# A change to a kernel

A Trainium2 kernel in Tile. Each change is traced through the code before it is run; then its result is given, and at the end why.

## The inputs

From the reference program:

~~~python
kernel_name = 'mk_seq_preln_d1_jaxref_r4_762ed8'
~~~

The reference program's inputs, by name, type and shape:

~~~text
L0_attn_x: float32 [8, 512, 256]
L0_attn_fWin: float32 [256, 1160]
L0_attn_fconvw: float32 [4, 1, 640]
L0_attn_fconvb: float32 [640]
L0_attn_fdtb: float32 [8]
L0_attn_fAlog: float32 [8]
L0_attn_fD: float32 [8]
L0_attn_fnormw: float32 [512]
L0_attn_fWout: float32 [512, 256]
L0_attn_bWin: float32 [256, 1160]
L0_attn_bconvw: float32 [4, 1, 640]
L0_attn_bconvb: float32 [640]
L0_attn_bdtb: float32 [8]
L0_attn_bAlog: float32 [8]
L0_attn_bD: float32 [8]
L0_attn_bnormw: float32 [512]
L0_attn_bWout: float32 [512, 256]
L0_attn_Wo: float32 [512, 256]
L0_attn_bo: float32 [256]
L0_ffn_W: float32 [256, 256]
L0_ffn_b: float32 [256]
L0_ffn_V_r: float32 [256, 32]
L0_ffn_C: float32 [256, 32]
~~~

## The kernel

This version passes the check below.

~~~python
from contextlib import ExitStack
import concourse.bass as bass
import concourse.tile as tile
from concourse import mybir
from concourse.masks import make_identity
from concourse._compat import with_exitstack
F32 = mybir.dt.float32
AF = mybir.ActivationFunctionType
ALU = mybir.AluOpType
PSUM = bass.MemoryType.PSUM
DRAM = bass.MemoryType.DRAM
P = 128
NB, L, DM = 8, 512, 256
NC = L // P
DI = 512
NS = 64
NH, HD = 8, 64
NK = DM // P
NBLK = DI // P
DPROJ = 2 * DI + 2 * NS + NH
XBC0, DT0 = DI, 2 * DI + 2 * NS
NSG = 2
R = 32
EPS = 1e-5
LOG1P_TERMS = 9
@with_exitstack
def tile_bimamba_ffn(
    ctx: ExitStack,
    tc: tile.TileContext,
    x: bass.AP,
    win: bass.AP,
    conv: bass.AP,
    heads: bass.AP,
    normw: bass.AP,
    wout_t: bass.AP,
    wo: bass.AP,
    bo: bass.AP,
    w_t: bass.AP,
    b_ffn: bass.AP,
    v_t: bass.AP,
    c_t: bass.AP,
    out: bass.AP,
):
    nc = tc.nc
    traced = nc.cur_bb.bb.instructions
    pinned = {"upto": len(traced)}
    def pin():
        for i in traced[pinned["upto"]:]:
            if i.engine in pinned:
                tc.add_manual_dep(
                    i, pinned[i.engine].name,
                    mybir.DependencyInfo(mybir.DependencyClass.NoSync, mybir.DependencyReason.DATA),
                    reason="order",
                )
            pinned[i.engine] = i
        pinned["upto"] = len(traced)
    pe, dve, act, pool, sp = nc.tensor, nc.vector, nc.scalar, nc.gpsimd, nc.sync
    const = ctx.enter_context(tc.tile_pool(name="const", bufs=1))
    dram = ctx.enter_context(tc.tile_pool(name="dram", bufs=2, space=DRAM))
    p_seed = ctx.enter_context(tc.tile_pool(name="p_seed", bufs=1, space=PSUM))
    p_proj = ctx.enter_context(tc.tile_pool(name="p_proj", bufs=3, space=PSUM))
    p_tr = ctx.enter_context(tc.tile_pool(name="p_tr", bufs=2, space=PSUM))
    p_y = ctx.enter_context(tc.tile_pool(name="p_y", bufs=2, space=PSUM))
    xin = ctx.enter_context(tc.tile_pool(name="xin", bufs=2))
    seqp = ctx.enter_context(tc.tile_pool(name="seq", bufs=2))
    small = ctx.enter_context(tc.tile_pool(name="small", bufs=2))
    convp = ctx.enter_context(tc.tile_pool(name="conv", bufs=2))
    chp = ctx.enter_context(tc.tile_pool(name="chunk", bufs=2))
    outp = ctx.enter_context(tc.tile_pool(name="outp", bufs=2))
    def ps(p, shape, name):
        return p.tile(shape, F32, name=name, tag=p.name)
    xt = {}
    def load(b, chunks=1):
        xt[b] = xin.tile([P, NC, DM], F32, name=f"x_{b}", tag="x")
        for c in range(0, NC, NC // chunks):
            cs = slice(c, c + NC // chunks)
            sp.dma_start(out=xt[b][:, cs], in_=x[b].rearrange("(c p) d -> p c d", p=P)[:, cs])
    win_sb = const.tile([P, 2, NK, DT0], F32, name="win_sb")
    wdt = const.tile([P, NK, 184], F32, name="wdt")
    conv_sb = const.tile([P, 2, NBLK + 1, 5], F32, name="conv_sb")
    normw_sb = const.tile([P, 2, NBLK], F32, name="normw_sb")
    bo_sb = const.tile([P, DM], F32, name="bo_sb")
    bf_sb = const.tile([P, DM], F32, name="bf_sb")
    dcol = const.tile([P, 2, NBLK], F32, name="dcol")
    dtb_col = const.tile([P, 1], F32, name="dtb_col")
    a_col = const.tile([P, 1], F32, name="a_col")
    def load_win(d, cols):
        sp.dma_start(out=win_sb[:, d, :, cols], in_=win[d].rearrange("(k p) n -> p k n", p=P)[:, :, cols])
    load(0, NC)
    for d in range(2):
        act.dma_start(out=conv_sb[:, d], in_=conv[d].rearrange("(k p) j -> p k j", p=P))
    load_win(0, slice(XBC0, DT0))
    load(1)
    load_win(1, slice(XBC0, DT0))
    pool.memset(wdt, 0.0)
    for d in range(2):
        act.dma_start(
            out=wdt[:, :, 56 + 64 * d:64 + 64 * d],
            in_=win[d].rearrange("(k p) n -> p k n", p=P)[:, :, DT0:DT0 + NH],
        )
        rows = slice(d * 64, (d + 1) * 64)
        for to, j in ((dtb_col, 0), (a_col, 1)):
            act.dma_start(
                out=to[rows, :], in_=heads[j, d].unsqueeze(0).unsqueeze(2).to_broadcast([NC * NSG, NH, 1])
            )
    for d in range(2):
        load_win(d, slice(0, XBC0))
    for d in range(2):
        sp.dma_start(out=normw_sb[:, d], in_=normw[d].rearrange("(k p) -> p k", p=P))
        for two in range(2):
            sp.dma_start(
                out=dcol[two * HD:(two + 1) * HD, d, :],
                in_=heads[2, d].rearrange("(k two) -> two k", two=2)[two:two + 1, :].to_broadcast([HD, NBLK]),
            )
    ident = const.tile([P, P], F32, name="ident")
    make_identity(nc, ident)
    seed = p_seed.tile([P, NC * P], F32, name="seed")
    ones = const.tile([P, 1], F32, name="ones")
    pool.memset(ones, 1.0)
    zeros = const.tile([P, P], F32, name="zeros")
    pool.memset(zeros, 0.0)
    neghalf = const.tile([P, NC], F32, name="neghalf")
    pool.memset(neghalf, -0.5)
    samed = const.tile([P, P], F32, name="samed")
    pool.memset(samed, 0.0)
    pool.memset(samed[:64, :64], 1.0)
    pool.memset(samed[64:, 64:], 1.0)
    fold = const.tile([P, 64], F32, name="fold")
    pool.tensor_tensor(fold, ident[:, :64], ident[:, 64:], ALU.add)
    cbd = []
    for i in range(2):
        cbd.append(const.tile([P, NC, 2, P], F32, name=f"cbd{i}"))
        pool.memset(cbd[i], 0.0)
    wy = const.tile([P, 2, NBLK, DM], F32, name="wy")
    wf = const.tile([P, NK, DM], F32, name="wf")
    staged = {}
    def load_weights():
        for d in range(2):
            wot = chp.tile([P, NK, DI], F32, name=f"wot{d}", tag="lam", bufs=6)
            sp.dma_start(out=wot, in_=wout_t[d].rearrange("(k p) n -> p k n", p=P))
            wo_sb = chp.tile([P, NK, DM], F32, name=f"wo_sb{d}", tag="yg", bufs=12)
            sp.dma_start(out=wo_sb, in_=wo[d * DM:(d + 1) * DM].rearrange("(k p) n -> p k n", p=P))
            staged[d] = wot, wo_sb
        wt_sb = chp.tile([P, NK, DM], F32, name="wt_sb", tag="yg", bufs=12)
        sp.dma_start(out=wt_sb, in_=w_t.rearrange("(k p) n -> p k n", p=P))
        vt_sb = outp.tile([R, DM], F32, name="vt_sb", tag="xh2")
        sp.dma_start(out=vt_sb, in_=v_t)
        ct_sb = outp.tile([R, DM], F32, name="ct_sb", tag="xh2")
        sp.dma_start(out=ct_sb, in_=c_t)
        staged["ffn"] = wt_sb, vt_sb, ct_sb
        sp.dma_start(out=bo_sb, in_=bo.to_broadcast([P, DM]))
        sp.dma_start(out=bf_sb, in_=b_ffn.to_broadcast([P, DM]))
    def prepare_wy(d):
        wot, wo_sb = staged[d]
        for blk in range(NBLK):
            pw = ps(p_y, [P, DM], f"pwy_{d}_{blk}")
            for k in range(NK):
                pe.matmul(
                    pw, lhsT=wot[:, k, blk * P:(blk + 1) * P], rhs=wo_sb[:, k, :],
                    start=(k == 0), stop=(k == NK - 1),
                )
            act.activation(wy[:, d, blk, :], pw, AF.Copy, scale=normw_sb[:, d, blk:blk + 1])
    def prepare_wf():
        wt_sb, vt_sb, ct_sb = staged["ffn"]
        for k in range(NK):
            pw = ps(p_y, [P, DM], f"pwf_{k}")
            pe.matmul(pw, lhsT=vt_sb[:, k * P:(k + 1) * P], rhs=ct_sb, start=True, stop=True)
            dve.tensor_tensor(wf[:, k, :], pw, wt_sb[:, k, :], ALU.add)
    def statistics(src, n, name, only=None, mv=None):
        if mv is None:
            mv = small.tile([P, n, 2], F32, name=f"{name}_mv", tag=f"mv{n}")
        for c in range(n) if only is None else only:
            st = small.tile([P, 6], F32, name=f"{name}_st{c}", tag="st", bufs=4)
            dve.bn_stats(st, src[:, c, :])
            dve.bn_aggr(mv[:, c, :], st)
        return mv
    def scales(mv, n, name):
        rs = small.tile([P, n], F32, name=f"{name}_rs", tag=f"lnrs{n}")
        nm = small.tile([P, n], F32, name=f"{name}_nm", tag=f"lnnm{n}")
        pool.tensor_scalar(rs, mv[:, :, 1], 1.0, EPS, ALU.mult, ALU.add)
        pool.tensor_tensor(rs, rs, neghalf[:, :n], ALU.pow)
        pool.tensor_tensor(nm, mv[:, :, 0], rs, ALU.mult)
        pool.tensor_scalar(nm, nm, -1.0, None, ALU.mult)
        return rs, nm
    seq = {b: {} for b in range(NB)}
    def stats1(b, c0):
        seq[b]["mv"] = statistics(xt[b], NC, f"ln1_{b}", range(c0, c0 + 2), seq[b].get("mv"))
    def scales1(b):
        seq[b]["rsnm"] = scales(seq[b].pop("mv"), NC, f"ln1_{b}")
    def norm1(b):
        rs, nm = seq[b].pop("rsnm")
        for c in range(NC):
            act.activation(
                xt[b][:, c, :], xt[b][:, c, :], AF.Identity, bias=nm[:, c:c + 1], scale=rs[:, c:c + 1]
            )
    def turn1(b, k):
        if k == 0:
            seq[b]["xhT"] = seqp.tile([P, NK, L], F32, name=f"xhT_{b}", tag="xhT", bufs=3)
        pt = ps(p_tr, [P, L], f"pxh_{b}_{k}")
        for c in range(NC):
            pe.transpose(pt[:, c * P:(c + 1) * P], xt[b][:, c, k * P:(k + 1) * P], ident)
        act.copy(seq[b]["xhT"][:, k, :], pt)
        if k == NK - 1:
            xt.pop(b)
    def sm(name, b0, shape=(P, P), bufs=1):
        return small.tile(list(shape), F32, name=f"{name}_{b0}", tag=name, bufs=bufs)
    F, W = slice(0, 64), slice(64, P)
    def steps_v(b0):
        pd = ps(p_tr, [P, P], f"pdt_{b0}")
        n = 0
        for i in range(NSG):
            for c in range(NC):
                w0 = 56 - (c * NSG + i) * NH
                for k in range(NK):
                    pe.matmul(
                        pd, lhsT=wdt[:, k, w0:w0 + P], rhs=seq[b0 + i]["xhT"][:, k, c * P:(c + 1) * P],
                        start=(n == 0), stop=(n == NSG * NC * NK - 1),
                    )
                    n += 1
        v = sm("v", b0)
        act.activation(v, pd, AF.Identity, bias=dtb_col[:, 0:1])
        return v
    class Steps:
        def __init__(self, b0, v):
            self.b0, self.v = b0, v
            self.r, self.dt, self.dec, self.wl = (sm(k, b0) for k in ("r", "dt", "dec", "wl"))
        def begin(m):
            pzu = ps(p_tr, [P, 2, P], f"pzu_{m.b0}")
            m.z, m.u = pzu[:, 0, :], pzu[:, 1, :]
            act.activation(m.u, m.v, AF.Abs)
            act.activation(m.u, m.u, AF.Exp, scale=-1.0)
        def ratio(m):
            dve.tensor_scalar(m.z, m.u, 2.0, None, ALU.add)
            dve.reciprocal(m.r, m.z)
            dve.tensor_tensor(m.z, m.u, m.r, ALU.mult)
            act.activation(m.u, m.z, AF.Square)
        def series(m):
            pol, u = m.r, m.u
            dve.tensor_scalar(pol, u, 1.0 / (2 * LOG1P_TERMS - 1), None, ALU.mult)
            for j in range(LOG1P_TERMS - 2, 0, -1):
                dve.scalar_tensor_tensor(pol, pol, 1.0 / (2 * j + 1), u, ALU.add, ALU.mult)
            dve.scalar_tensor_tensor(pol, pol, 1.0, m.z, ALU.add, ALU.mult)
            dve.tensor_scalar(u, m.v, 0.0, None, ALU.max)
            dve.scalar_tensor_tensor(m.dt, pol, 2.0, u, ALU.mult, ALU.add)
            dve.tensor_scalar(u, m.dt, a_col[:, 0:1], -1e30, ALU.mult, ALU.max)
            act.activation(u, u, AF.Exp)
            m.da = m.v
            act.copy(m.da, u)
        def decays(m):
            dec, wl, da, u = m.dec, m.wl, m.da, m.u
            dve.memset(wl[F, P - 1:P], 1.0)
            dve.memset(wl[W, 0:1], 1.0)
            dve.tensor_tensor_scan(wl[F, P - 2::-1], u[F, P - 1:0:-1], zeros[F, 1:], 1.0, ALU.mult, ALU.add)
            dve.tensor_tensor_scan(wl[W, 1:], u[W, :P - 1], zeros[W, 1:], 1.0, ALU.mult, ALU.add)
            dve.memset(da[F, 0:1], 0.0)
            dve.memset(da[W, P - 1:P], 0.0)
            dve.tensor_tensor_scan(dec[F], u[F], zeros[F], 1.0, ALU.mult, ALU.add)
            dve.tensor_tensor_scan(dec[W, ::-1], u[W, ::-1], zeros[W], 1.0, ALU.mult, ALU.add)
            g = {"rows": (m.dt, wl, dec)}
            g["dat"] = dram.tile([P, P], F32, name=f"dat_{m.b0}", tag="dat")
            g["dec"] = dram.tile([P, P], F32, name=f"dec_{m.b0}", tag="dec")
            sp.dma_start(out=g["dat"], in_=da)
            sp.dma_start(out=g["dec"], in_=dec)
            for i in range(NSG):
                seq[m.b0 + i]["g"], seq[m.b0 + i]["i"] = g, i
        def weigh(m):
            pool.tensor_tensor(m.wl, m.wl, m.dt, ALU.mult)
    def steps_by_token(b0):
        g = seq[b0]["g"]
        dt, wl, dec = g.pop("rows")
        pt = ps(p_tr, [P, 2, P], f"pdw_{b0}")
        pe.transpose(pt[:, 0, :], dt, ident)
        pe.transpose(pt[:, 1, :], wl, ident)
        g["dw"] = sm("dw", b0, (P, 2, P), bufs=2)
        act.copy(g["dw"], pt)
        last = sm("last", b0, (P, 64))
        act.activation(last[F], fold[F], AF.Copy, scale=dec[F, P - 1:P])
        act.activation(last[W], fold[W], AF.Copy, scale=dec[W, 0:1])
        pt = ps(p_tr, [P, NC, NSG * NH], f"ptot_{b0}")
        pe.matmul(pt.rearrange("p c j -> p (c j)"), lhsT=samed, rhs=last, start=True, stop=True)
        g["tot"] = sm("tot", b0, (P, NC, NSG * NH), bufs=2)
        act.copy(g["tot"][F], pt[F])
        act.copy(g["tot"][W], pt[W, ::-1, :])
    class Block:
        def __init__(self, b, d, blk):
            self.b, self.d, self.blk, self.s = b, d, blk, seq[b]
        def project(self):
            b, d, blk, s = self.b, self.d, self.blk, self.s
            if ("xc", d) not in s and blk < NBLK:
                s["xc", d] = seqp.tile([P, NBLK, L], F32, name=f"xc_{b}_{d}", tag="xc", bufs=4)
            c0 = XBC0 + blk * P
            pp = self.pp = ps(p_proj, [P, L], f"pp_{b}_{d}_{blk}")
            for k in range(NK):
                pe.matmul(
                    pp, lhsT=win_sb[:, d, k, c0:c0 + P], rhs=s["xhT"][:, k, :],
                    start=(k == 0), stop=(k == NK - 1),
                )
            if blk == NBLK:
                self.acc = convp.tile([P, L], F32, name=f"acc_{b}_{d}", tag="acc")
            else:
                self.acc = s["xc", d][:, blk, :]
            self.w = conv_sb[:, d, blk, :]
        def tap(self):
            act.activation(self.acc, self.pp, AF.Identity, bias=self.w[:, 4:5], scale=self.w[:, 3:4])
        def convolve(self):
            for j in range(1, 4):
                to, of = slice(j, L), slice(0, L - j)
                if self.d:
                    to, of = of, to
                dve.scalar_tensor_tensor(
                    self.acc[:, to], self.pp[:, of], self.w[:, 3 - j:4 - j], self.acc[:, to],
                    ALU.mult, ALU.add,
                )
        def silu(self):
            b, d, s = self.b, self.d, self.s
            if self.blk < NBLK:
                act.activation(self.acc, self.acc, AF.Silu)
                return
            if "bb" not in s:
                s["bb"] = seqp.tile([P, NC, P], F32, name=f"bb_{b}", tag="bb")
                s["cc"] = seqp.tile([P, NC, P], F32, name=f"cc_{b}", tag="cc")
            bs, cs = slice(0, NS), slice(NS, P)
            for to, rows in ((s["bb"], bs), (cbd[b % 2][:, :, d, :], cs), (s["cc"], cs)):
                half = to[d * NS:(d + 1) * NS]
                act.activation(
                    half if d == 0 else half[:, ::-1, :],
                    self.acc[rows, :].rearrange("p (c t) -> p c t", c=NC), AF.Silu,
                )
    def tokenwise_b(b):
        s = seq[b]
        pt = ps(p_tr, [P, NC, P], f"pbn_{b}")
        for c in range(NC - 1):
            pe.transpose(pt[:, c, :], s["bb"][:, c, :], ident)
        s["bn"] = seqp.tile([P, NC - 1, P], F32, name=f"bn_{b}", tag="bn")
        act.copy(s["bn"], pt[:, :NC - 1, :])
    def hb(ap):
        return ap.rearrange("p (h e) -> p h e", h=NH)
    class Pair:
        def __init__(self, b, c):
            self.b, self.c, self.s = b, c, seq[b]
            self.cn = (c, NC - 1 - c)
            self.tcol = [slice(n * P, (n + 1) * P) for n in self.cn]
            self.name = f"{b}_{c}"
            self.r0 = [d * 64 + (n * NSG + self.s["i"]) * NH for d, n in enumerate(self.cn)]
            self.xdt, self.xw = {}, {}
        def tile(self, tag, shape, bufs=2, d=""):
            return chp.tile(list(shape), F32, name=f"{tag}_{self.name}_{d}", tag=tag, bufs=bufs)
        def fetch(m):
            m.lam = [m.tile("lam", (P, NH, P), 6, d) for d in range(2)]
            for d in range(2):
                sp.dma_start(out=m.lam[d].rearrange("p h t -> p (h t)"), in_=m.spread("dat", d, P))
        def fetch_dec(m):
            if m.c:
                m.dec = m.tile("dec", (P, NH, P))
                for d in range(2):
                    sp.dma_start(
                        out=m.dec[d * NS:(d + 1) * NS].rearrange("p h t -> p (h t)"),
                        in_=m.spread("dec", d, NS),
                    )
        def spread(m, key, d, rows):
            of = m.s["g"][key][m.r0[d]:m.r0[d] + NH, :]
            return of.rearrange("h t -> (h t)").unsqueeze(0).to_broadcast([rows, NH * P])
        def scale_c(m):
            if m.c:
                pool.tensor_tensor(
                    m.dec, m.dec, m.s["cc"][:, m.c, :].unsqueeze(1).to_broadcast([P, NH, P]), ALU.mult
                )
        def scan(m, d):
            for a in range(2):
                lam = m.lam[d].rearrange("p (a h) t -> p a (h t)", a=2)[:, a, :]
                sd = seed
                if d:
                    lam, sd = lam[:, ::-1], seed[:, ::-1]
                dve.tensor_tensor_scan(lam, lam, sd, 0.0, ALU.mult, ALU.add)
        def turn(m, d):
            pt = ps(p_tr, [P, DI], f"pxs_{m.name}_{d}")
            for blk in range(NBLK):
                pe.transpose(pt[:, blk * P:(blk + 1) * P], m.s["xc", d][:, blk, m.tcol[d]], ident)
            m.xw[d] = m.tile("xs", (P, DI), 4, d)
            act.copy(m.xw[d], pt)
        def scale_x(m, d):
            dw = m.s["g"]["dw"]
            cols = slice(m.r0[d], m.r0[d] + NH)
            m.xdt[d] = m.tile("xdt", (P, DI), 4, d)
            for j, to in ((0, m.xdt[d]), (1, m.xw[d])):
                if j == 0 or m.c < NC - 1:
                    pool.tensor_tensor(
                        hb(to), hb(m.xw[d]), dw[:, j, cols].unsqueeze(2).to_broadcast([P, NH, HD]), ALU.mult
                    )
        def cb(m):
            m.pcb = ps(p_tr, [P, 2, P], f"cb_{m.name}")
            pe.matmul(
                m.pcb.rearrange("p d t -> p (d t)"), lhsT=m.s["bb"][:, m.c, :],
                rhs=cbd[m.b % 2][:, m.c].rearrange("p d t -> p (d t)"), start=True, stop=True,
            )
        def mix(m, d):
            dve.tensor_tensor(
                m.lam[d], m.lam[d], m.pcb[:, d, :].unsqueeze(1).to_broadcast([P, NH, P]), ALU.mult
            )
        def skip(m, d):
            yg = m.s["yg", d, m.cn[d]] = m.tile("yg", (P, NBLK, P), 12, d)
            for blk in range(NBLK):
                act.activation(
                    yg[:, blk, :], m.s["xc", d][:, blk, m.tcol[d]], AF.Copy, scale=dcol[:, d, blk:blk + 1]
                )
        def gate(m, d):
            if d == 0:
                m.sz = m.tile("sz", (P, 2, NBLK, P))
            pz = ps(p_proj, [P, NBLK, P], f"pz_{m.name}_{d}")
            for blk in range(NBLK):
                for k in range(NK):
                    pe.matmul(
                        pz[:, blk, :], lhsT=win_sb[:, d, k, blk * P:(blk + 1) * P],
                        rhs=m.s["xhT"][:, k, m.tcol[d]], start=(k == 0), stop=(k == NK - 1),
                    )
            m.pz = pz
        def gate_silu(m, d):
            act.activation(m.sz[:, d], m.pz, AF.Silu)
        def decay_state(m):
            if 0 < m.c < NC - 1:
                tot = m.s["g"]["tot"][:, m.c, m.s["i"] * NH:(m.s["i"] + 1) * NH]
                m.h_new = m.tile("h", (P, DI))
                pool.tensor_tensor(
                    hb(m.h_new), hb(m.s["h"]), tot.unsqueeze(2).to_broadcast([P, NH, HD]), ALU.mult
                )
        def outputs(m):
            m.py = [ps(p_y, [P, NBLK, P], f"py_{m.name}_{d}") for d in range(2)]
            def add(d, h, lhsT, rhs, first, last):
                blk, two = divmod(h, 2)
                pe.matmul(
                    m.py[d][two * HD:(two + 1) * HD, blk, :], lhsT=lhsT, rhs=rhs, start=first, stop=last,
                    skip_group_check=True,
                )
            order = [(d, 2 * blk + two) for blk in range(NBLK) for d in range(2) for two in range(2)]
            if m.c:
                for d, h in order:
                    rows = slice(d * NS, (d + 1) * NS)
                    add(d, h, m.s["h"][rows, h * HD:(h + 1) * HD], m.dec[rows, h, :], h < 2, False)
            for d in range(2):
                for h in range(NH):
                    add(d, h, m.xdt[d][:, h * HD:(h + 1) * HD], m.lam[d][:, h, :], m.c == 0 and h < 2, h >= NH - 2)
        def add_state(m):
            if m.c == NC - 1:
                return
            pst = ps(p_proj, [P, DI], f"pst_{m.name}")
            for d in range(2):
                rows = slice(d * NS, (d + 1) * NS)
                pe.matmul(pst[rows, :], lhsT=m.s["bn"][:, m.c, rows], rhs=m.xw[d], start=True, stop=True)
            if m.c == 0:
                m.h_new = m.tile("h", (P, DI))
                act.copy(m.h_new, pst)
            else:
                dve.tensor_tensor(m.h_new, m.h_new, pst, ALU.add)
            m.s["h"] = m.h_new
        def evict(m, d):
            yg = m.s["yg", d, m.cn[d]]
            dve.tensor_tensor(yg, m.py[d], yg, ALU.add)
        def times_gate(m, d):
            yg = m.s["yg", d, m.cn[d]]
            pool.tensor_tensor(yg, yg, m.sz[:, d], ALU.mult)
        def square(m, d):
            act.activation(m.sz[:, d], m.s["yg", d, m.cn[d]], AF.Square)
        def norm_sum(m):
            m.ss = ps(p_tr, [P, 2], f"ss_{m.name}")
            for d in range(2):
                pe.matmul(m.ss[:, d:d + 1], lhsT=m.sz[:, d, 0, :], rhs=ones, start=True, stop=True)
        def norm_mean(m):
            m.rs = small.tile([P, 2], F32, name=f"rms_{m.name}", tag="rms", bufs=8)
            dve.tensor_scalar(m.rs, m.ss, 1.0 / DI, EPS, ALU.mult, ALU.add)
        def norm_power(m):
            pool.tensor_tensor(m.rs, m.rs, neghalf[:, :2], ALU.pow)
            for d in range(2):
                m.s["rs", d, m.cn[d]] = m.rs[:, d:d + 1]
        def presum(m):
            sq = m.sz
            pool.tensor_tensor(sq[:, :, :2], sq[:, :, :2], sq[:, :, 2:], ALU.add)
            pool.tensor_tensor(sq[:, :, 0], sq[:, :, 0], sq[:, :, 1], ALU.add)
    class Tail:
        def __init__(self, b, c):
            self.b, self.c, self.s, self.name = b, c, seq[b], f"{b}_{c}"
            self.rows = slice(c * P, (c + 1) * P)
        def load(t):
            t.x1 = outp.tile([P, 1, DM], F32, name=f"x1_{t.name}", tag="x1", bufs=4)
            sp.dma_start(out=t.x1[:, 0, :], in_=x[t.b, t.rows, :])
        def bias1(t):
            pool.tensor_tensor(t.x1[:, 0, :], t.x1[:, 0, :], bo_sb, ALU.add)
        def project(t):
            t.pm = ps(p_proj if t.b == NB - 1 else p_y, [P, 2, DM], f"pm_{t.name}")
            for d in range(2):
                yg = t.s.pop(("yg", d, t.c))
                for blk in range(NBLK):
                    pe.matmul(
                        t.pm[:, d, :], lhsT=yg[:, blk, :], rhs=wy[:, d, blk, :],
                        start=(blk == 0), stop=(blk == NBLK - 1),
                    )
        def residual(t):
            for d in range(2):
                dve.scalar_tensor_tensor(
                    t.x1[:, 0, :], t.pm[:, d, :], t.s["rs", d, t.c], t.x1[:, 0, :], ALU.mult, ALU.add
                )
            t.mv = statistics(t.x1, 1, f"ln2_{t.name}")
        def scales(t):
            t.rs, t.nm = scales(t.mv, 1, f"ln2_{t.name}")
        def norm2(t):
            t.xh = outp.tile([P, DM], F32, name=f"xh2_{t.name}", tag="xh2")
            act.activation(t.xh, t.x1[:, 0, :], AF.Identity, bias=t.nm, scale=t.rs)
        def bias2(t):
            pool.tensor_tensor(t.x1[:, 0, :], t.x1[:, 0, :], bf_sb, ALU.add)
        def turn(t):
            pt = ps(p_tr, [P, NK, P], f"pxt_{t.name}")
            for k in range(NK):
                pe.transpose(pt[:, k, :], t.xh[:, k * P:(k + 1) * P], ident)
            t.xT = outp.tile([P, NK, P], F32, name=f"xT_{t.name}", tag="xT")
            act.copy(t.xT, pt)
        def ffn(t):
            t.pf = ps(p_y, [P, DM], f"pf_{t.name}")
            for k in range(NK):
                pe.matmul(t.pf, lhsT=t.xT[:, k, :], rhs=wf[:, k, :], start=(k == 0), stop=(k == NK - 1))
        def add_ffn(t):
            dve.tensor_tensor(t.x1[:, 0, :], t.pf, t.x1[:, 0, :], ALU.add)
        def store(t):
            sp.dma_start(out=out[t.b, t.rows, :], in_=t.x1[:, 0, :])
    blocks = [(d, blk) for blk in [NBLK, *range(NBLK)] for d in range(2)]
    first = {key: Block(0, *key) for key in blocks}
    xh = xt[0]
    halves = []
    for c0 in range(0, NC, 2):
        mv = statistics(xh[:, c0:c0 + 2], 2, f"ln1_0_{c0}")
        halves.append(scales(mv, 2, f"ln1_0_{c0}"))
    for half, (rs, nm) in enumerate(halves):
        c = 2 * half
        act.activation(xh[:, c, :], xh[:, c, :], AF.Identity, bias=nm[:, 0:1], scale=rs[:, 0:1])
        c += 1
        dve.tensor_scalar(xh[:, c, :], xh[:, c, :], rs[:, 1:2], nm[:, 1:2], ALU.mult, ALU.add)
    seq[0]["xhT"] = seqp.tile([P, NK, L], F32, name="xhT_0", tag="xhT", bufs=3)
    pt = [ps(p_tr, [P, L], f"pxh_0_{k}") for k in range(NK)]
    for c in range(NC):
        for k in range(NK):
            pe.transpose(pt[k][:, c * P:(c + 1) * P], xh[:, c, k * P:(k + 1) * P], ident)
    act.copy(seq[0]["xhT"][:, 0, :], pt[0])
    dve.tensor_copy(seq[0]["xhT"][:, 1, :], pt[1])
    xt.pop(0)
    for j in range(NC):
        dve.tensor_copy(seed[:, j * P:(j + 1) * P], ident)
    def projected(*key):
        first[key].project()
        first[key].tap()
    projected(0, NBLK)
    projected(0, 0)
    projected(0, 1)
    stats1(1, 0)
    first[0, NBLK].convolve()
    stats1(1, 2)
    scales1(1)
    norm1(1)
    for k in range(NK):
        turn1(1, k)
    first[0, NBLK].silu()
    v = steps_v(0)
    st = Steps(0, v)
    st.begin()
    act.activation(a_col, a_col, AF.Exp)
    first[0, 0].convolve()
    dve.tensor_scalar(a_col, a_col, -1.0, None, ALU.mult)
    st.ratio()
    first[0, 0].silu()
    projected(1, NBLK)
    first[0, 1].convolve()
    st.series()
    first[0, 1].silu()
    projected(1, 0)
    first[1, NBLK].convolve()
    st.decays()
    st.weigh()
    first[1, NBLK].silu()
    projected(1, 1)
    load_weights()
    first[1, 0].convolve()
    tokenwise_b(0)
    steps_by_token(0)
    first[1, 0].silu()
    projected(0, 2)
    first[1, 1].convolve()
    first[1, 1].silu()
    load(2)
    order = [(b, c) for b in range(NB) for c in range(NC)]
    n = len(order)
    pairs = {i: Pair(*order[i]) for i in range(2)}
    for i in range(2):
        pairs[i].fetch()
        pairs[i].fetch_dec()
    q = pairs[0]
    projected(1, 2)
    first[0, 2].convolve()
    first[0, 2].silu()
    projected(0, 3)
    first[1, 2].convolve()
    first[1, 2].silu()
    projected(1, 3)
    q.scan(0)
    first[0, 3].convolve()
    first[0, 3].silu()
    q.turn(0)
    q.scale_x(0)
    first[1, 3].convolve()
    q.skip(0)
    first[1, 3].silu()
    q.gate(0)
    q.gate_silu(0)
    q.turn(1)
    q.scale_x(1)
    q.gate(1)
    q.gate_silu(1)
    q.cb()
    q.skip(1)
    q.mix(0)
    q.scan(1)
    q.mix(1)
    prepare_wy(0)
    prepare_wy(1)
    prepare_wf()
    pin()
    todo = {}
    for b in range(1, NB):
        if b == 1:
            share = ((0, 0, 4), (0, 1, 3), (0, 2, 3))
        elif b % NSG:
            share = ((b - 2, 3, 3), (b - 1, 0, 3), (b - 1, 1, 2), (b - 1, 2, 2))
        else:
            share = ((b - 2, 3, 3), (b - 1, 0, 1), (b - 1, 1, 3), (b - 1, 2, 3))
        k = 0
        for bb, c, m in share:
            todo[bb, c] = [Block(b, *blocks[k + j]) for j in range(m)]
            k += m
    ends = [(b, c) for b in range(NB) for c in (1, 2, 0, 3)]
    begin = [min(j + NC - 1, n - 1 + (j % NC) // 2) if j >= n - NC else j + NC - 1 for j in range(n)]
    tails = {}
    def when(t, *what):
        for one in t if isinstance(t, list) else [t]:
            if one is not None:
                for w in what:
                    getattr(one, w)()
    def begun(at):
        return [tails[j] for j in range(n) if begin[j] == at]
    st = late = before = None
    for i in range(n + 2):
        p, q = pairs.get(i), pairs.get(i + 1)
        b, c = order[i] if i < n else (NB, 0)
        t, t0 = begun(i), begun(i - 1)
        work = todo.get((b, c), [])
        work = work + [None] * (4 - len(work))
        even = b % NSG == 0
        ahead = b + 2 if even else b + 1
        if i + 2 < n:
            pairs[i + 2] = Pair(*order[i + 2])
            pairs[i + 2].fetch()
        if even and c == 0 and b + 3 < NB:
            load(b + 3)
        if not even and c == 1 and b + 3 < NB:
            load(b + 3)
        when(t0, "scales", "norm2", "bias2")
        when(before, "norm_power")
        if p:
            p.decay_state()
        when(late, "silu")
        if p:
            p.outputs()
            for d in range(2):
                p.evict(d)
                p.times_gate(d)
            p.add_state()
        if q:
            for d in range(2):
                q.turn(d)
        when(work[0], "project")
        if p:
            for d in range(2):
                p.square(d)
        when(work[0], "tap")
        when(t0, "turn")
        if q:
            q.cb()
            q.gate(0)
            q.gate_silu(0)
            for d in range(2):
                q.scale_x(d)
        if st and c == 0:
            st.begin()
            st.ratio()
        if q:
            for d in range(2):
                q.scan(d)
            q.skip(0)
        when(work[0], "convolve", "silu")
        if q:
            q.mix(0)
            q.mix(1)
        if st and c == 0:
            st.series()
            st.decays()
            st.weigh()
        when(t0, "ffn", "add_ffn")
        when(t, "bias1")
        if p:
            p.presum()
        if q:
            q.scale_c()
        when(t, "project", "residual")
        if even and 1 <= c <= 2 and ahead + 1 < NB:
            stats1(ahead + 1, 2 * c - 2)
        if even and c == 0 and ahead < NB:
            stats1(ahead, 2)
            if b == 0:
                stats1(ahead, 0)
            scales1(ahead)
        if not even and c == 3 and b + 3 < NB:
            stats1(b + 3, 0)
        if even and c == 2 and ahead + 1 < NB:
            scales1(ahead + 1)
        when(work[1], "project", "tap")
        if q:
            q.skip(1)
        when(work[1], "convolve")
        if q:
            q.gate(1)
            q.gate_silu(1)
        when(work[1], "silu")
        if p:
            p.norm_sum()
            p.norm_mean()
        if c == 0 and b + 1 < NB:
            tokenwise_b(b + 1)
        for w in work[2:]:
            when(w, "project", "tap", "convolve")
        if b == 0:
            when(work[3], "silu")
        late, before = work[2], p
        if i + 2 < n:
            pairs[i + 2].fetch_dec()
        when(t0, "store")
        for j in range(n):
            if begin[j] == i + 1:
                tails[j] = Tail(*ends[j])
                tails[j].load()
        if even and c in (1, 3) and ahead < NB:
            one = ahead + (c == 3)
            norm1(one)
            turn1(one, 0)
            turn1(one, 1)
            if c == 3:
                st = Steps(ahead, steps_v(ahead))
        if not even and c == 1 and st:
            steps_by_token(ahead)
            st = None
        pairs.pop(i, None)
        pin()
def kernel(**inputs):
    import numpy as np
    import concourse.bacc as bacc
    from concourse.bass_utils import run_bass_kernel_spmd
    g = {k: np.asarray(v) for k, v in inputs.items()}
    def both(name):
        return [g[f"L0_attn_f{name}"], g[f"L0_attn_b{name}"]]
    arrays = {
        "x": g["L0_attn_x"],
        "win": np.stack(both("Win")),
        "conv": np.stack(
            [np.concatenate([w[:, 0, :].T, b[:, None]], axis=1) for w, b in zip(both("convw"), both("convb"))]
        ),
        "heads": np.stack([np.stack(both(n)) for n in ("dtb", "Alog", "D")]),
        "normw": np.stack(both("normw")),
        "wout_t": np.stack([w.T for w in both("Wout")]),
        "wo": g["L0_attn_Wo"],
        "bo": g["L0_attn_bo"][None, :],
        "w_t": g["L0_ffn_W"].T,
        "b_ffn": g["L0_ffn_b"][None, :],
        "v_t": g["L0_ffn_V_r"].T,
        "c_t": g["L0_ffn_C"].T,
    }
    arrays = {f"in_{k}_dram": np.ascontiguousarray(v) for k, v in arrays.items()}
    nc = bacc.Bacc("TRN2", target_bir_lowering=False, num_devices=1)
    args = [
        nc.dram_tensor(k, v.shape, mybir.dt.from_np(v.dtype), kind="ExternalInput").ap()
        for k, v in arrays.items()
    ]
    args.append(nc.dram_tensor("out_0_dram", (NB, L, DM), F32, kind="ExternalOutput").ap())
    with tile.TileContext(nc) as tc:
        tile_bimamba_ffn(tc, *args)
    r = run_bass_kernel_spmd(nc, [arrays], core_ids=[0])
    return r.results[0]["out_0_dram"]
~~~

## The check

Each version is built for the chip and then run in the instruction-level simulator with its race detector on. The run must end, and the outputs must be finite and agree with the reference within bounds. A version can fail by a data race, a semaphore race, a deadlock, NaN or inf, wrong values, a read of memory that it has not written, or a refusal by the build. The simulator fills memory that was never written with NaN and refuses most reads of bytes that still belong to an earlier tile. Tile gives a tile its slot at its first write; tiles of one tag take their slots in the order in which the code first writes them, while other ready work may be reordered; a deadlock over slots is found when the kernel is built. The race detector takes semaphore waits and drains, with what follows from them, as order. Queue order serves between TensorE's matmuls and transposes, except in the row-tile case below; on another engine it does not order a compute instruction's write after an earlier compute instruction's read, whatever the distance. It also counts as data races, when nothing orders them, two engines on one PSUM bank and 32-partition quadrant, reads included; two matmuls from different row tiles of one tiling mode into one bank and quadrant; and two Pool instructions in which different Q7 cores both read or both write the same 16 partitions, the cores being counted from each operand's start partition. A wait on an engine's compute instruction covers its earlier compute instructions. Most reads of SBUF or PSUM bytes last written under another tensor's name are refused, padding included.

## Change 1, to the kernel above

~~~diff
--- before.py
+++ after.py
@@ -217,22 +217,21 @@
                         start=(n == 0), stop=(n == NSG * NC * NK - 1),
                     )
                     n += 1
-        v = sm("v", b0)
+        v, e = sm("v", b0), sm("dec", b0)
         act.activation(v, pd, AF.Identity, bias=dtb_col[:, 0:1])
-        return v
+        act.activation(e, v, AF.Abs)
+        act.activation(e, e, AF.Exp, scale=-1.0)
+        return v, e
     class Steps:
-        def __init__(self, b0, v):
-            self.b0, self.v = b0, v
-            self.r, self.dt, self.dec, self.wl = (sm(k, b0) for k in ("r", "dt", "dec", "wl"))
-        def begin(m):
+        def __init__(self, b0, v, e):
+            self.b0, self.v, self.dec = b0, v, e
+            self.r, self.dt, self.wl = (sm(k, b0) for k in ("r", "dt", "wl"))
+        def ratio(m):
             pzu = ps(p_tr, [P, 2, P], f"pzu_{m.b0}")
             m.z, m.u = pzu[:, 0, :], pzu[:, 1, :]
-            act.activation(m.u, m.v, AF.Abs)
-            act.activation(m.u, m.u, AF.Exp, scale=-1.0)
-        def ratio(m):
-            dve.tensor_scalar(m.z, m.u, 2.0, None, ALU.add)
+            dve.tensor_scalar(m.z, m.dec, 2.0, None, ALU.add)
             dve.reciprocal(m.r, m.z)
-            dve.tensor_tensor(m.z, m.u, m.r, ALU.mult)
+            dve.tensor_tensor(m.z, m.dec, m.r, ALU.mult)
             act.activation(m.u, m.z, AF.Square)
         def series(m):
             pol, u = m.r, m.u
@@ -556,9 +555,7 @@
     for k in range(NK):
         turn1(1, k)
     first[0, NBLK].silu()
-    v = steps_v(0)
-    st = Steps(0, v)
-    st.begin()
+    st = Steps(0, *steps_v(0))
     act.activation(a_col, a_col, AF.Exp)
     first[0, 0].convolve()
     dve.tensor_scalar(a_col, a_col, -1.0, None, ALU.mult)
@@ -643,9 +640,9 @@
     def begun(at):
         return [tails[j] for j in range(n) if begin[j] == at]
     st = late = before = None
-    for i in range(n + 2):
-        p, q = pairs.get(i), pairs.get(i + 1)
-        b, c = order[i] if i < n else (NB, 0)
+    for i in range(n):
+        p, q = pairs[i], pairs.get(i + 1)
+        b, c = order[i]
         t, t0 = begun(i), begun(i - 1)
         work = todo.get((b, c), [])
         work = work + [None] * (4 - len(work))
@@ -654,58 +651,57 @@
         if i + 2 < n:
             pairs[i + 2] = Pair(*order[i + 2])
             pairs[i + 2].fetch()
-        if even and c == 0 and b + 3 < NB:
-            load(b + 3)
-        if not even and c == 1 and b + 3 < NB:
+        if (c == 0 if even else c == 1) and b + 3 < NB:
             load(b + 3)
         when(t0, "scales", "norm2", "bias2")
         when(before, "norm_power")
-        if p:
-            p.decay_state()
+        p.decay_state()
         when(late, "silu")
-        if p:
-            p.outputs()
-            for d in range(2):
-                p.evict(d)
-                p.times_gate(d)
-            p.add_state()
+        p.outputs()
+        for d in range(2):
+            p.evict(d)
+            p.times_gate(d)
+        p.add_state()
         if q:
             for d in range(2):
                 q.turn(d)
         when(work[0], "project")
-        if p:
-            for d in range(2):
-                p.square(d)
+        for d in range(2):
+            p.square(d)
         when(work[0], "tap")
         when(t0, "turn")
+        if even and c in (1, 3) and ahead < NB:
+            turn1(ahead + (c == 3), 0)
+            turn1(ahead + (c == 3), 1)
         if q:
             q.cb()
             q.gate(0)
             q.gate_silu(0)
             for d in range(2):
                 q.scale_x(d)
+            q.scan(0)
         if st and c == 0:
-            st.begin()
             st.ratio()
         if q:
-            for d in range(2):
-                q.scan(d)
+            q.scan(1)
             q.skip(0)
-        when(work[0], "convolve", "silu")
+        if not (st and c == 0):
+            when(work[0], "convolve", "silu")
         if q:
             q.mix(0)
             q.mix(1)
+        when(t0, "ffn", "add_ffn")
         if st and c == 0:
             st.series()
-            st.decays()
-            st.weigh()
-        when(t0, "ffn", "add_ffn")
         when(t, "bias1")
-        if p:
-            p.presum()
+        p.presum()
         if q:
             q.scale_c()
         when(t, "project", "residual")
+        if st and c == 0:
+            st.decays()
+            st.weigh()
+            when(work[0], "convolve", "silu")
         if even and 1 <= c <= 2 and ahead + 1 < NB:
             stats1(ahead + 1, 2 * c - 2)
         if even and c == 0 and ahead < NB:
@@ -725,10 +721,11 @@
             q.gate(1)
             q.gate_silu(1)
         when(work[1], "silu")
-        if p:
-            p.norm_sum()
-            p.norm_mean()
-        if c == 0 and b + 1 < NB:
+        p.norm_sum()
+        p.norm_mean()
+        if even and c in (0, 2) and ahead < NB:
+            norm1(ahead + (c == 2))
+        if c == 2 and b + 1 < NB:
             tokenwise_b(b + 1)
         for w in work[2:]:
             when(w, "project", "tap", "convolve")
@@ -742,18 +739,22 @@
             if begin[j] == i + 1:
                 tails[j] = Tail(*ends[j])
                 tails[j].load()
-        if even and c in (1, 3) and ahead < NB:
-            one = ahead + (c == 3)
-            norm1(one)
-            turn1(one, 0)
-            turn1(one, 1)
-            if c == 3:
-                st = Steps(ahead, steps_v(ahead))
+        if even and c == 3 and ahead < NB:
+            st = Steps(ahead, *steps_v(ahead))
         if not even and c == 1 and st:
             steps_by_token(ahead)
             st = None
-        pairs.pop(i, None)
+        pairs.pop(i)
         pin()
+    t, t0 = begun(n), begun(n - 1)
+    when(before, "norm_power")
+    for one in t0:
+        when(one, "scales", "norm2", "bias2")
+    for one in t:
+        when(one, "bias1", "project", "residual", "scales", "norm2", "bias2")
+    for one in t0 + t:
+        when(one, "turn", "ffn", "add_ffn", "store")
+    pin()
 def kernel(**inputs):
     import numpy as np
     import concourse.bacc as bacc
~~~

### Trace

1. The hunks, in order.
- `steps_v`: takes `sm("dec")` early as `e`, writes Abs then Exp there, and returns `v, e`.
- `Steps`: receives `dec`; `begin` is gone. PSUM tile `pzu` (tag p_tr) is now made in `ratio`, which reads `m.dec` instead of `m.u`.
- Prologue: `Steps(0, *steps_v(0))`.
- Loop: `range(n + 2)` becomes `range(n)`, and `p` is always present. The two load conditions are merged.
- `turn1` moves up, before `q.cb` (tags xhT, p_tr). `ratio` goes between the scans. `series`, `decays` and `weigh` move; at those trips `work[0]` convolve and silu come after `weigh`.
- `norm1` moves to c 0 and 2 of even b. `tokenwise_b` moves from c 0 to c 2.
- A new epilogue handles the last tails (tags xh2, xT, x1, p_tr, p_y, p_proj) and is followed by `pin()`.

2. `dec` as scratch. Its tag has bufs=1. The earlier `dec` is last read by `last` in `steps_by_token` (odd b, c 1) and by the DMA into DRAM. The next `e` is first written at even b, c 3, which is later. `act.activation(e, v, AF.Abs)` writes the full [128,128] before `ratio` reads it. `decays` then overwrites `dec` with both scans, rows F and W, under the same tile name. This closes.

3. `ratio` operands. `dve.tensor_scalar(m.z, m.dec, 2.0, ...)` reads SBUF and writes fp32 PSUM. `dve.tensor_tensor(m.z, m.dec, m.r, ...)` has two SBUF inputs, both starting at partition 0. `m.u` is first written by Square from `m.z`, and `series` reads it afterwards, so nothing unwritten is read. The PSUM note permits at most one PSUM tensor input for a VectorE instruction; here there is none or one. Legal.

4. Does `pzu` starve p_tr (bufs=2)? At odd b, c 0, `q.cb` holds one slot for `pcb` until `mix(1)`, and `pzu` takes the other. Between `ratio` and the end of `decays` the loop has scan, skip, mix, ffn (p_y), presum, scale_c, project (p_y or p_proj) and residual. None takes p_tr. The t0 `turn` precedes `q.cb`. The later `norm_sum` comes after `decays`. Closes.

5. Moved `work[0]` convolve. Its `pp` in p_proj (3 bufs) stays live with `pz` of gate(0). Work[1]'s project follows `when(work[0], "convolve", "silu")`. `pst` is released by its copy or add. In the trips with a live `st`, tails have b < 7 and use p_y. Two held slots fit in three.

6. `norm1` and `turn1`. At b=0, c=0: `stats1(2, 2)`, `stats1(2, 0)` and `scales1(2)` precede `norm1(2)`; `turn1(2, ...)` follows at c=1. For x_3: stats at c=1 and c=2, scales at c=2, norm at c=2, turn at c=3. A middle trip, b=4: `stats1(6,0)` ran at b=3, c=3, then `stats1(6,2)` at c=0. xhT has three slots. xhT_{b+3} at (b,3) takes that of xhT_b, whose last gate, for pair (b,3), ran as `q` at (b,2). xhT_{b+2} at (b,1) takes xhT_{b-1}'s, last read at (b-1,2). The load condition is the same as the two old ones. `steps_v` at c=3 follows both turns. Closes.

7. `tokenwise_b(b + 1)` at c 2. `bb` of b+1 is complete after the silu of the two NBLK blocks: (0,0) for b+1=1, and (b-1,3) otherwise. The first `bn` reader is `add_state` of pair (b+1,0), two trips later. bb_{b+1}'s slot is rewritten only at (b+1,3) for sequence b+3. Closes.

8. Tails at the end. n=32. `begin` gives j=27 → 30, j=28 → min(31,31)=31, j=29 → min(32,31)=31, j=30 → min(33,32)=32, j=31 → 32. So at i=31 `t0` is tail 27 and `t` is tails 28 and 29, which get bias1, project and residual only. Tails 30 and 31 are created and loaded at i=31. In the epilogue, `t0` = 28, 29 and `t` = 30, 31. `before` is pair 31, so `norm_power` supplies its rs first. The dropped `late` is None, since no todo key has b=7. x1 has 4 bufs: tail 31 takes tail 27's, stored just before. Closes.

9. Which xh2 slots does the epilogue need? `t.xh = outp.tile([P, DM], ..., tag="xh2")` has no bufs, so outp's 2 apply. The norm2 writes come in the order 28, 29, 30, 31, all before any `turn`. Readers of xh_28 and xh_29 are only the transposes in `turn`. So norm2_30 waits for turn_28, and norm2_31 waits for turn_29. Both turns are later in the code; whether that is fatal depends on engine order.

10. Engine order. The final `pin()` chains every new instruction to the preceding one on its engine by `tc.add_manual_dep(i, pinned[i.engine].name, ...)`. The chains are:
- ScalarE: norm2_28, norm2_29, norm2_30, norm2_31, then the copy to xT_28 (`act.copy(t.xT, pt)`), copy xT_29, and so on.
- TensorE: project_30, project_31, turn_28, ffn_28, turn_29, ffn_29, and so on, because the last loop does `when(one, "turn", "ffn", "add_ffn", "store")` per tail.

11. Can norm2_30 proceed? turn_28 needs project_30 and project_31 ahead of it. Those need yg and two p_proj slots (of 3, with pm_28 and pm_29 already consumed by their residuals), and nothing from norm2_30. turn_28 needs xh_28 and a p_tr slot; `ss` of pair 31 has been read by `norm_mean`. turn_28 runs, xh_28 is freed, and norm2_30 takes its slot. This tile alone closes.

12. Can norm2_31 proceed? It needs xh_29 released, hence turn_29. turn_29 is pinned after ffn_28. ffn_28 reads `t.xT` of tail 28, written by ScalarE's copy. That copy is pinned after norm2_31. The cycle is norm2_31 → turn_29 → ffn_28 → copy xT_28 → norm2_31. Reordering of ready work cannot break it, since both engine edges are explicit. xh_30 cannot yield its slot either, because turn_30 is later still on TensorE.

13. Was the cycle present before? The old i=32 trip ran scales, norm2, turn and ffn for 28 and 29 before i=33 ran norm2 for 30 and 31. With two tails per group, two xh2 slots sufficed. Putting four norm2 writes ahead of the first turn is new.

14. Other epilogue tags. lnrs1, lnnm1 and mv1 (2 bufs) are released by norm2 and scales of earlier tails, ahead of the next writes. xT and pf are per tail and sequential. None adds a cycle.

15. Weighing. The dec scratch, pzu, the turn and norm moves and tokenwise all close. The xh2 cycle does not depend on timing: two slots, four writes, and pinned ScalarE and TensorE orders. It should surface when the build allots slots, before any simulation. The forecast is a deadlock at norm2 of tail 31.

Verdict before the run: it deadlocks (chance of passing: 3 in 100).

### Result

The version deadlocked.

~~~text
DeadlockException: Deadlock detected!
Tile xh2_7_3_6345 (needed by I-6346, InstActivation from kernel.py::505) is waiting for a slot of tag 'xh2' of pool 'outp' (bufs=2); all of that tag's slots are held by xh2_7_0_6320, xh2_7_2_6295.
If the tiles on a line above must be live at the same time, raise bufs= for their tag or give some of them another tag.
  line 788, in kernel: with tile.TileContext(nc) as tc:
~~~

## Trying a fix

Step 12 found this: the waiting xh2_7_3 is tail 31's tile, and the holders xh2_7_2 and xh2_7_0 belong to tails 29 and 30 under bufs=2. The epilogue must place the `turn` of tails 28 and 29 before `norm2` of tails 30 and 31.

~~~diff
--- before.py
+++ after.py
@@ -752,6 +752,10 @@
         when(one, "scales", "norm2", "bias2")
     for one in t:
-        when(one, "bias1", "project", "residual", "scales", "norm2", "bias2")
-    for one in t0 + t:
+        when(one, "bias1", "project", "residual")
+    for one in t0:
+        when(one, "turn", "ffn", "add_ffn", "store")
+    for one in t:
+        when(one, "scales", "norm2", "bias2")
+    for one in t:
         when(one, "turn", "ffn", "add_ffn", "store")
     pin()
~~~

ScalarE now copies xT_28 and xT_29 before norm2_30, so both xh2 slots are free without waiting on later work. Projection and residuals of tails 30 and 31 still come first; mv1 slots are released by scales of 28 and 29, and four x1 buffers cover four tails. No tile or byte of space is added. The remaining risk is a race or wrong value elsewhere in the change that the failed build hid, which looks small. Chance of passing: 88 in 100.

The patched version passed the check.

The run confirms that the epilogue now gets its xh2 slots, and the check found no fault in the rest of the change; the patched version was not run on a chip, and no hunk was tested alone. The patch cures the fault. It gives up issuing `norm2` of tails 30 and 31 ahead of the first turns. "must place" is too strong: by step 11, norm2_30 could stay ahead of both turns.

## Why change 1 failed

The deciding rule comes from the message and the code: a slot is held until the readers of its tile are done, while `pin()` fixes each engine's order, so a slot's last reader may not depend on an instruction pinned behind the write that waits for that slot. Before the change, the trip structure protected these lines: turn and ffn of one pair of tails preceded norm2 of the next.

On a chip. The build stops while the instructions are being ordered, so no program exists and nothing reaches a chip.

The trace in hindsight. The forecast was right. Step 12 decided it, and step 11 also holds, since the message shows that tail 30's tile did obtain a slot. Tail 29 is (7,2) and tail 30 is (7,0), as `ends` orders c by 1, 2, 0, 3.

The patched version keeps all the other hunks of the change. Its pass bears out, for this check and for the hunks together, the conclusions of steps 2 to 7: the `dec` scratch, `pzu`, the moved convolve, norm1, turn1 and `tokenwise_b`.

To carry over. When a loop's last trips are unrolled into an epilogue that groups a stage across more tiles than the tag has bufs, list the tag's writes and its readers in the pinned order of each engine, and check that each slot's last reader does not depend on an instruction pinned behind the next write.
